# A change to a kernel

A Trainium2 kernel in raw Bass. Each change is traced through the code before it is run; then its result is given, and at the end why.

## The inputs

The reference program's inputs, by name, type and shape:

~~~text
L0_attn_resid: float32 [4, 1024, 1024]
L0_attn_Wq: float32 [1024, 1024]
L0_attn_Wk: float32 [1024, 256]
L0_attn_Wv: float32 [1024, 256]
L0_attn_Wo: float32 [1024, 1024]
L0_ffn_lora_A: float32 [8, 16, 1024]
L0_ffn_lora_B: float32 [8, 1024, 16]
L0_ffn_W: float32 [1024, 1024]
L0_ffn_bias: float32 [1024]
L0_ffn_lora_weights: float32 [8]
L0_c: float32 [4, 1024]
L0_wmod: float32 [1024, 6144]
~~~

## The kernel

This version passes the check below. Parts that the changes do not touch are left out, as marked.

~~~python
from contextlib import ExitStack
import concourse.bass as bass
from concourse import mybir
from concourse.alu_op_type import AluOpType as ALU
import math
import numpy as np
F32 = mybir.dt.float32
F32R = mybir.dt.float32r
BF16 = mybir.dt.bfloat16
ACT = mybir.ActivationFunctionType
AX = mybir.AxisListType
P = 128
B, T, D = 4, 1024, 1024
H, KV, DH = 32, 8, 32
G = H // KV
DC = D // P
TT = T // P
HALF = 512
NMOD = 6
NLORA, RANK = 8, 16
LORA_SCALE = 2.0
EPS = 1e-5
SM_SCALE = 1.0 / math.sqrt(DH)
MASKED = -1e30
MHI, MLO = 3 * DH, 3 * DH + 1
KS = MLO + 1
CHUNKS = [("k", 0), ("k", 1), ("v", 0), ("v", 1)] + [("q", g) for g in range(KV)]
NC = len(CHUNKS)
HB = 2 * B
NG = B * KV
ROPED = [c for c in range(NC) if CHUNKS[c][0] != "v"]
NRP = len(ROPED)
XB = 4
STAGES = 2
PPS, TPS, QF, QST = 3, 2, 2, 3
TURN_V = {3: 0, 4: 1}
TURN_H = {5: (0, 1), 6: (2, 3), 7: (4, 5), 8: (6, 7)}
HEADS_Q, HEADS_K = 2, 4
EXP_UNITS = []
for _hf in range(2):
    for _j in range(4 * _hf + 4):
        _lo = max(HALF * _hf, P * _j)
        _n = HALF * (_hf + 1) - _lo
        for _hs in ([(0, 1), (2, 3)] if _n > 256 else [(0, 1, 2, 3)]):
            EXP_UNITS.append((_hf, _j, _hs, _lo, _n))
NE = len(EXP_UNITS)
DIAGONAL = [u for u in range(NE) if EXP_UNITS[u][3] == P * EXP_UNITS[u][1]]
ND = len(DIAGONAL)
RING_UNITS = [u for u in range(NE) if EXP_UNITS[u][1] > 0]
NR = len(RING_UNITS)
TAIL_FROM = {0: 4, 1: 7}
QUADS = [[u for u in range(NE) if EXP_UNITS[u][:2] == k] for k in sorted(set(e[:2] for e in EXP_UNITS))]
NQ = len(QUADS)
QUAD_OF = {u: q for q in range(NQ) for u in QUADS[q]}
FIRST_OF = [min(u for u in range(NE) if EXP_UNITS[u][0] == hf) for hf in range(2)]
LAST_OF = [max(u for u in range(NE) if EXP_UNITS[u][0] == hf) for hf in range(2)]
FIRST_QUAD, LAST_QUAD = [QUAD_OF[u] for u in FIRST_OF], [3, NQ - 1]
TAIL = [[u for u in RING_UNITS if EXP_UNITS[u][0] == hf and EXP_UNITS[u][1] >= TAIL_FROM[hf]] for hf in range(2)]
POOL_ADDS = [u for u in RING_UNITS if u not in TAIL[0] + TAIL[1]]
NP = len(POOL_ADDS)
POOL_DONE = [sum(EXP_UNITS[u][0] <= hf for u in POOL_ADDS) for hf in range(2)]
MAX_UNITS = []
for _i in range(TT):
    _n = P * (_i + 1)
    for _lo in range(0, _n, HALF):
        _w = min(HALF, _n - _lo)
        _per = HALF // _w if _w in (P, 2 * P) else 1
        for _h in range(0, G, _per):
            MAX_UNITS.append((_i, _lo, _w, tuple(range(_h, _h + _per)), _lo + _w == _n))
NM = len(MAX_UNITS)
LARGE = 3.4028234e38
WIDE = [i for i in range(TT) if P * (i + 1) > HALF]
RING = 12
BATCH = 2
QS = 3
SS, MS = 2, 3
LAG = 2
SUM_AT = {1: 6, 0: 12}
AHEAD = 5
TURN_AT = 17
INV_AT = (9, 12, 15)
FETCH_AT, FIRST_AT, LORA_AT = (25, 2), (26, 3), (28, 13)
SCALE_AT, SPLIT_HI_AT, SPLIT_LO_AT, COEF_AT = (26, 12), (27, 10), (28, 3), (29, 10)
PARTS = [(2, 4), (3, 9), (4, 14), (5, 19)]
MOD_AT, MOD_OUT, MOD_IN = 3, 8, 13
QUARTER = D // 4
MAX_TICK = [m * NE // NM - AHEAD for m in range(NM)]
def group_steps(n):
    steps = []
    for u in range(NE):
        if n < NG:
            steps.append(("scores", n, u))
        for at, t in ((n + 1, u), (n + 2, u - NE)):
            if at < NG:
                steps += [("max", at, m) for m in range(NM) if MAX_TICK[m] == t]
        for hf in range(2):
            at = n - 1 if hf else n
            if u == SUM_AT[hf] and 0 <= at < NG:
                steps.append(("sum", at, hf))
        if n + 1 < NG and u == TURN_AT:
            steps.append(("turn", n + 1))
        if n % KV == 0 and 0 < n < NG and u in INV_AT:
            steps.append((("inv_in", "inv", "inv_out")[INV_AT.index(u)], n // KV - 1))
        for kind, at in (("fetch", FETCH_AT), ("first", FIRST_AT), ("scale", SCALE_AT), ("split_hi", SPLIT_HI_AT),
                         ("split_lo", SPLIT_LO_AT), ("lora", LORA_AT), ("coef", COEF_AT)):
            if (n, u) == at:
                steps.append((kind, 0))
        for i, (part, group) in enumerate(PARTS):
            if n == group and u in (MOD_AT, MOD_OUT, MOD_IN):
                steps.append(({MOD_AT: "mod", MOD_OUT: "mod_out", MOD_IN: "mod_in"}[u], i))
        at, v = (n, u - LAG) if u >= LAG else (n - 1, u - LAG + NE)
        if 0 <= at < NG and v == QUADS[QUAD_OF[v]][-1] and QUAD_OF[v] % BATCH == BATCH - 1:
            steps += [("values", at, q) for q in range(QUAD_OF[v] - BATCH + 1, QUAD_OF[v] + 1)]
    return steps
STEPS = [s for n in range(NG + 1) for s in group_steps(n)]
FIRST_MAXIMA = [(0, m) for m in range(NM)] + [(1, m) for m in range(NM) if MAX_TICK[m] < 0]
UNIT_AT = {}
for _c in range(1, NC):
    for _k in (range(1, DC - 1) if _c in (3, 4) else range(1, DC, 2)):
        if len(UNIT_AT) < len(FIRST_MAXIMA):
            UNIT_AT[len(UNIT_AT)] = (_c, _k)
assert len(UNIT_AT) == len(FIRST_MAXIMA)
TURN_FIRST = NM + 2
SMALL = [s for s in STEPS if s[0] in ("max", "turn", "sum", "mod")]
BANK = {s: i % MS for i, s in enumerate(SMALL)}
BEFORE = {s: SMALL[i - MS] if i >= MS else None for i, s in enumerate(SMALL)}
class Signal:
    def __init__(self, nc, ctx, name, per, step=1, start=0):
        self.sem, self.per, self.step, self.start = ctx.enter_context(nc.semaphore(name)), per, step, start
    def at(self, rnd, k):
        rnd, later = rnd if isinstance(rnd, tuple) else (rnd, 0)
        return rnd * (self.per * self.step) + (k + later * self.per) * self.step + self.start
class Count:
    def __init__(self, nc, ctx, name, step=1):
        self.sem, self.step = ctx.enter_context(nc.semaphore(name)), step
    def at(self, k):
        return k * self.step
class Early:
    def __init__(self, nc, ctx):
        def sb(name, shape, dt=F32):
            return ctx.enter_context(nc.sbuf_tensor(name, shape, dt))
        self.w_hi = sb("w_hi", [P, NC, DC, P], F32R)
        self.xt = [sb(f"x_in{i}", [P, D]) for i in range(XB)]
        with ExitStack() as before:
            self.wm0 = before.enter_context(nc.sbuf_tensor("wm0", [P, DC // 2, 4, HALF], F32))
        self.h0 = [sb("h_hi0", [P, DC, HALF], F32R), sb("h_lo0", [P, DC, HALF], F32R)]
        self.raw = [sb(f"w_raw{i}", [P, DC, P]) for i in range(STAGES)]
        self.hf = [sb(f"h_raw{i}", [P, HALF]) for i in range(TPS)]
class Shared:
    def __init__(self, nc, ctx):
        def sb(name, shape, dt=F32):
            return ctx.enter_context(nc.sbuf_tensor(name, shape, dt))
        q0, self.V, q1 = sb("q_stack0", [P, G, T], F32R), sb("v", [P, 2, TT, KV * DH]), sb("q_stack1", [P, G, T], F32R)
        self.qs, self.ks = [q0, q1], [sb(f"k_stack{i}", [P, T], F32R) for i in range(2)]
        self.maskS = sb("mask_q_k", [P, 2, G, P], BF16)[:, 0, :, :]
        self.identr = sb("ident_b", [P, 2, P], BF16)[:, 0, :]
        self.mhl = sb("neg_max_hilo", [P, P], F32R)[:, :]
        self.mrow = sb("neg_max_rows", [2 * G * TT, P], F32R)[:, :]
        self.negm = sb("neg_max", [P, 2, G, TT])[:, :, :, :]
        self.mfull = sb("neg_max_and_hi", [P, G * TT, 2])[:, :, :]
        def count(name, step=1):
            return Count(nc, ctx, name, step)
        self.s_st = [count(f"stack_loaded{i}", 16 * 6) for i in range(QS)]
        self.s_v = [count(f"v_loaded{i}", 16) for i in range(2)]
        self.s_p1, self.s_mx, self.s_mc, self.s_mh, self.s_ml, self.s_mt, self.s_me = (count(n) for n in (
            "max_scores", "max_taken", "max_joined", "max_hi", "max_lo", "max_turned", "max_rows"))
        self.s_mr = [count(f"max_stacked{i}", 32) for i in range(QS)]
        self.s_qs = [count(f"qk_stored{i}", 16) for i in range(QST)]
        self.s_vs = count("v_stored", 16)
        self.init = count("max_init")
def fetch_stack(sp, sh, qs, ks, qk_in, n):
    b, g, s = n // KV, n % KV, n % QS
    for row, part in enumerate((0, 0, 1)):
        sp.dma_start(qs[DH * row:DH * row + DH, :, :].bitcast(F32),
                     qk_in[b, HEADS_Q + g, part].rearrange("(h d) t -> d h t", d=DH)).then_inc(sh.s_st[s].sem, 16)
    for row, part in enumerate((0, 1, 0)):
        k = DH * (g % HEADS_K)
        sp.dma_start(ks[DH * row:DH * row + DH, :].bitcast(F32),
                     qk_in[b, g // HEADS_K, part, k:k + DH, :]).then_inc(sh.s_st[s].sem, 16)
def fetch_v(sp, sh, v_in, b):
    sp.dma_start(sh.V[:, b % 2, :, :], v_in[b].rearrange("(i p) d -> p i d", p=P)).then_inc(sh.s_v[b % 2].sem, 16)
def stack_rows(sp, sh, qs, n):
    sp.wait_ge(sh.s_me.sem, sh.s_me.at(n + 1))
    for i in range(2):
        sp.dma_start(qs[MHI + i:MHI + i + 1, :, :].rearrange("a h (i n) -> a (h i) n", n=P).bitcast(F32),
                     sh.mrow[G * TT * i:G * TT * (i + 1), :].bitcast(F32)).then_inc(sh.s_mr[n % QS].sem, 16)
def max_product(nc, sh, qs, ks, bank, m):
    i, lo, w, hs, diag = MAX_UNITS[m]
    dst = bank[:, 0:len(hs) * w].rearrange("p (h n) -> p h n", h=len(hs))
    first = diag and w == P
    if first:
        nc.tensor.matmul(dst[:, :, :], sh.identr, sh.maskS[:, 0:len(hs), :], start=True, stop=False)
    for a, h in enumerate(hs):
        last = nc.tensor.matmul(dst[:, a, :], qs[0:MHI, h, i * P:(i + 1) * P], ks[0:MHI, lo:lo + w],
                                start=not first and (a == 0 or not diag), stop=not diag or first and a == len(hs) - 1)
    if diag and not first:
        last = nc.tensor.matmul(dst[:, :, w - P:w], sh.identr, sh.maskS[:, 0:len(hs), :], start=False, stop=True)
    last.then_inc(sh.s_p1.sem, 1)
def max_reduce(nc, dve, sh, bank, n, m):
    i, lo, w, hs, diag = MAX_UNITS[m]
    dve.wait_ge(sh.s_p1.sem, sh.s_p1.at(NM * n + m + 1))
    if m == 0 and n:
        dve.wait_ge(sh.s_ml.sem, sh.s_ml.at(n))
    src = bank[:, 0:len(hs) * w].rearrange("p (h n) -> p h n", h=len(hs))
    nc.vector.tensor_reduce(sh.negm[:, lo // HALF, hs[0]:hs[-1] + 1, i:i + 1], src, AX.X, ALU.max,
                            negate=True).then_inc(sh.s_mx.sem, 1)
def max_split(nc, dve, sh, n):
    both = sh.negm.rearrange("p s h i -> p (h i) s")
    dve.wait_ge(sh.s_mx.sem, sh.s_mx.at(NM * (n + 1)))
    nc.vector.tensor_reduce(sh.mfull[:, :, 0:1], both, AX.X, ALU.min).then_inc(sh.s_mc.sem, 1)
    nc.vector.tensor_reduce(sh.mfull[:, :, 1:2].bitcast(F32R), both, AX.X, ALU.min, negate=True).then_inc(sh.s_mc.sem, 1)
    if n:
        dve.wait_ge(sh.s_mt.sem, sh.s_mt.at(n))
    nc.vector.tensor_reduce(sh.mhl[:, 0:G * TT].rearrange("p (c o) -> p c o", o=1), both, AX.X, ALU.min
                            ).then_inc(sh.s_mh.sem, 1)
    dve.wait_ge(sh.s_mc.sem, sh.s_mc.at(2 * n + 2))
    with nc.allow_low_precision(reason="the low half: two terms, rounded once"):
        nc.vector.tensor_reduce(sh.mhl[:, G * TT:2 * G * TT].rearrange("p (c o) -> p c o", o=1), sh.mfull, AX.X, ALU.add
                                ).then_inc(sh.s_ml.sem, 1)
def qkv(nc, early, sh, consts, x_in, wq_in, wk_in, wv_in, c_in, wmod_in, silu_cols, mod_cols, rope_in, qk_out, v_out):
    x_t = x_in.rearrange("b (t p) d -> (b t) p d", p=P)
    with ExitStack() as ctx:
        def sb(name, shape, dt=F32):
            return ctx.enter_context(nc.sbuf_tensor(name, shape, dt))
        with ExitStack() as before:
            wm1 = before.enter_context(nc.sbuf_tensor("wm1", [P, DC // 2, 4, HALF], F32))
        h1 = [sb("h_hi1", [P, DC, HALF], F32R)[:, :, :], sb("h_lo1", [P, DC, HALF], F32R)[:, :, :]]
        h = [[t[:, :, :] for t in early.h0], h1]
        w_lo_rows = sb("w_lo", [P, NC, DC, P], F32R)
        w = [[t[:, c, :, :] for c in range(NC)] for t in (early.w_hi, w_lo_rows)]
        wm = [(early.wm0, wm1)[k // 4][:, k % 4, :, :] for k in range(DC)]
        qst = [sb(f"roped_hilo{i}", [P, 2, HALF], F32R) for i in range(QST)]
        vst = sb("v_rows", [P, 4, P])
        crow, erow, srow = (qst[i][0:B, :, :].rearrange("p a n -> p (a n)").bitcast(F32) for i in range(3))
        mrows = vst[:, :, :].rearrange("p i d -> p (i d)")
        qf = [sb(f"proj_raw{i}", [P, HALF]) for i in range(QF)]
        qc, rot = sb("proj_cos", [P, HALF]), sb("proj_rot", [P, HALF])
        xt = early.xt
        rope = sb("rope", [P, 2, T])
        hf = early.hf
        stats, mv, sd = sb("stats", [P, 4, 12]), sb("mean_var", [P, 4, 2]), sb("std", [P, 4, 4])
        ident = consts[:, 0:P]
        raw = [t[:, :, :] for t in early.raw]
        pps = [ctx.enter_context(nc.psum_tensor(f"proj_ps{i}", [P, HALF], F32)) for i in range(PPS)]
        tps = [ctx.enter_context(nc.psum_tensor(f"turn_ps{i}", [P, HALF], F32)) for i in range(TPS)]
        vps = ctx.enter_context(nc.psum_tensor("v_ps", [P, HALF], F32))
        mps = ctx.enter_context(nc.psum_tensor("mod_ps", [P, HALF], F32))
        ups = ctx.enter_context(nc.psum_tensor("mod_turned", [P, HALF], F32))
        max_banks = [mps, ups] + tps
        def count(name, step=1):
            return Count(nc, ctx, name, step)
        s_x = [count(f"x_loaded{i}", 16) for i in range(XB)]
        s_raw = [count(f"w_loaded{i}", 16) for i in range(STAGES)]
        s_rope = count("rope_loaded", 16)
        s_bn, s_ag, s_ve, s_sd, s_rs, s_nb = (count(n) for n in (
            "bn_stats", "bn_aggr", "var_eps", "std_ready", "rstd_ready", "shift_ready"))
        s_xh, s_tp, s_hs, s_hh, s_hl = (count(n) for n in (
            "x_normed", "x_turned", "h_ready", "h_hi_ready", "h_lo_ready"))
        s_wh, s_wl = count("w_hi_ready"), count("w_lo_ready")
        s_pj, s_pe = count("projected"), count("proj_taken")
        s_rc, s_sh, s_rm, s_rp, s_rh, s_rl = (count(n) for n in (
            "cos_done", "rot_ready", "sin_done", "roped", "rope_hi", "rope_lo"))
        s_vt, s_vc = count("v_turned"), count("v_taken")
        s_qs, s_vs = sh.s_qs, sh.s_vs
        s_c, s_wm = count("c_loaded", 16), [count(f"wm_loaded{k}", 16) for k in range(DC)]
        s_ce, s_c1, s_cr, s_cs, s_ct, s_cz, s_cc = (count(n) for n in (
            "c_exp_done", "c_one_added", "c_divided", "silu_rows", "silu_turned", "silu_zeroed", "silu_ready"))
        s_ma, s_mr, s_mt, s_mc = (count(n) for n in ("mod_summed", "mod_taken", "mod_rows_turned", "mod_cols_ready"))
        block = ctx.enter_context(nc.Block())
        def roped(m, c):
            return NRP * m + ROPED.index(c)
        @block.sync
        def _(sp):
            def load_x(m):
                if m:
                    sp.wait_ge(s_tp.sem, s_tp.at(DC * m))
                for t in range(4):
                    sp.dma_start(xt[t][:, :], x_t[4 * m + t]).then_inc(s_x[t].sem, 16)
            def load_w(c):
                i = c % STAGES
                if c >= STAGES:
                    sp.wait_ge(s_wl.sem, s_wl.at(c - STAGES + 1))
                kind, n = CHUNKS[c]
                src = {"q": wq_in, "k": wk_in, "v": wv_in}[kind]
                sp.dma_start(raw[i],
                             src[:, n * P:(n + 1) * P].rearrange("(k p) n -> p k n", p=P)).then_inc(s_raw[i].sem, 16)
            def store_qk(m, c):
                kind, n = CHUNKS[c]
                r = roped(m, c)
                sp.wait_ge(s_rl.sem, s_rl.at(r + 1))
                sp.dma_start(qk_out[m // 2, n if kind == "k" else HEADS_Q + n, :, :,
                                    (m % 2) * HALF:(m % 2 + 1) * HALF].rearrange("a p n -> p a n"),
                             qst[r % QST][:, :, :].bitcast(F32)).then_inc(s_qs[r % QST].sem, 16)
            def store_v(m, c):
                n = CHUNKS[c][1]
                sp.wait_ge(s_vc.sem, s_vc.at(2 * m + n + 1))
                sp.dma_start(v_out[m // 2, (m % 2) * HALF:(m % 2 + 1) * HALF, n * P:(n + 1) * P].rearrange(
                    "(i p) d -> p i d", p=P), vst[:, :, :]).then_inc(s_vs.sem, 16)
            def load_wm(k):
                sp.dma_start(wm[k], wmod_in[k * P:(k + 1) * P, 0:4 * HALF].rearrange("p (q n) -> p q n", q=4)
                             ).then_inc(s_wm[k].sem, 16)
# ... lines 302 to 338 left out
        def _(act):
            def std(m):
                act.wait_ge(s_ve.sem, s_ve.at(m + 1))
                nc.scalar.activation(sd[:, :, 1:2], sd[:, :, 0:1], ACT.Sqrt).then_inc(s_sd.sem, 1)
            def norm(m, t):
                x = xt[t]
                act.wait_ge(s_nb.sem, s_nb.at(m + 1))
                nc.scalar.activation(x[:, :], x[:, :], ACT.Identity, scale=sd[:, t, 2:3], bias=sd[:, t, 3:4]
                                     ).then_inc(s_xh.sem, 1)
            def w_hi(c):
                i = c % STAGES
                act.wait_ge(s_raw[i].sem, s_raw[i].at(c // STAGES + 1))
                nc.scalar.activation(w[0][c], raw[i], ACT.Copy
                                     ).then_inc(s_wh.sem, 1)
            def h_hi(m, k):
                act.wait_ge(s_hs.sem, s_hs.at(DC * m + k + 1))
                if m >= 2 and k == 0:
                    act.wait_ge(s_pj.sem, s_pj.at(NC * (m - 1)))
                nc.scalar.activation(h[m % 2][0][:, k, :], hf[k % TPS][:, :], ACT.Copy).then_inc(s_hh.sem, 1)
            def take(m, c):
                e = NC * m + c
                act.wait_ge(s_pj.sem, s_pj.at(e + 1))
                if e >= QF:
                    m0, c0 = (e - QF) // NC, (e - QF) % NC
                    if CHUNKS[c0][0] == "v":
                        act.wait_ge(s_vt.sem, s_vt.at(2 * m0 + CHUNKS[c0][1] + 1))
                    else:
                        act.wait_ge(s_rc.sem, s_rc.at(roped(m0, c0) + 1))
                        act.wait_ge(s_sh.sem, s_sh.at(roped(m0, c0) + 1))
                nc.scalar.copy(qf[e % QF][:, :], pps[e % PPS][:, :]).then_inc(s_pe.sem, 1)
            def take_v(m, n):
                v = 2 * m + n
                act.wait_ge(s_vt.sem, s_vt.at(v + 1))
                if v:
                    act.wait_ge(s_vs.sem, s_vs.at(v))
                nc.scalar.copy(vst[:, :, :], vps[:, :].rearrange("p (i d) -> p i d", i=4)).then_inc(s_vc.sem, 1)
            def rope_hi(m, c):
                r = roped(m, c)
                act.wait_ge(s_rp.sem, s_rp.at(r + 1))
                nc.scalar.activation(qst[r % QST][:, 0, :], qst[r % QST][:, 1, :].bitcast(F32), ACT.Copy
                                     ).then_inc(s_rh.sem, 1)
# ... lines 380 to 420 left out
            def moments(m, t):
                dve.wait_ge(s_x[t].sem, s_x[t].at(m + 1))
                if m and t == 0:
                    dve.wait_ge(s_xh.sem, s_xh.at(4 * m))
                for d in range(2):
                    last = nc.vector.bn_stats(stats[:, t, 6 * d:6 * d + 6], xt[t][:, d * HALF:(d + 1) * HALF])
                last.then_inc(s_bn.sem, 1)
                dve.wait_ge(s_bn.sem, s_bn.at(4 * m + t + 1))
                nc.vector.bn_aggr(mv[:, t, :], stats[:, t, :]).then_inc(s_ag.sem, 1)
                if t == 3:
                    dve.wait_ge(s_ag.sem, s_ag.at(4 * m + 4))
                    nc.vector.tensor_scalar(sd[:, :, 0:1], mv[:, :, 1:2], EPS, None, ALU.add).then_inc(s_ve.sem, 1)
            def rstd(m):
                dve.wait_ge(s_sd.sem, s_sd.at(m + 1))
                nc.vector.reciprocal(sd[:, :, 2:3], sd[:, :, 1:2]).then_inc(s_rs.sem, 1)
                dve.wait_ge(s_rs.sem, s_rs.at(m + 1))
                nc.vector.scalar_tensor_tensor(out=sd[:, :, 3:4], in0=mv[:, :, 0:1], scalar=-1.0, in1=sd[:, :, 2:3],
                                               op0=ALU.mult, op1=ALU.mult).then_inc(s_nb.sem, 1)
            def modulate(m, k):
                n = DC * m + k
                dve.wait_ge(s_tp.sem, s_tp.at(n + 1))
                if n >= TPS:
                    dve.wait_ge(s_hl.sem, s_hl.at(n - TPS + 1))
                b = m // 2
                nc.vector.tensor_scalar(hf[n % TPS][:, :], tps[n % TPS][:, :],
                                        mod_cols[:, k, 0, b:b + 1], mod_cols[:, k, 1, b:b + 1],
                                        ALU.mult, ALU.add).then_inc(s_hs.sem, 1)
# ... lines 448 to 514 left out
            def w_lo(c):
                i = c % STAGES
                pool.wait_ge(s_wh.sem, s_wh.at(c + 1))
                nc.gpsimd.tensor_tensor(w[1][c], raw[i], w[0][c].bitcast(F32), ALU.subtract).then_inc(s_wl.sem, 1)
            def h_lo(m, k):
                pool.wait_ge(s_hh.sem, s_hh.at(DC * m + k + 1))
                nc.gpsimd.tensor_tensor(h[m % 2][1][:, k, :], hf[k % TPS][:, :], h[m % 2][0][:, k, :].bitcast(F32),
                                        ALU.subtract).then_inc(s_hl.sem, 1)
            def rope_lo(m, c):
                r = roped(m, c)
                pool.wait_ge(s_rh.sem, s_rh.at(r + 1))
                lo = qst[r % QST][:, 1, :]
                nc.gpsimd.tensor_tensor(lo, lo.bitcast(F32), qst[r % QST][:, 0, :].bitcast(F32), ALU.subtract
                                        ).then_inc(s_rl.sem, 1)
# ... lines 529 to 552 left out
            def turn_h(m, k):
                n = DC * m + k
                if k == 0:
                    pe.wait_ge(s_xh.sem, s_xh.at(4 * (m + 1)))
                if n >= TPS:
                    pe.wait_ge(s_hs.sem, s_hs.at(n - TPS + 1))
                for t in range(4):
                    last = nc.tensor.transpose(tps[n % TPS][:, t * P:(t + 1) * P],
                                               xt[t][:, k * P:(k + 1) * P], ident)
                last.then_inc(s_tp.sem, 1)
# ... lines 563 to 592 left out
            def turn_v(m, n):
                v, e = 2 * m + n, NC * m + 2 + n
                pe.wait_ge(s_pe.sem, s_pe.at(e + 1))
                if v:
                    pe.wait_ge(s_vc.sem, s_vc.at(v))
                for i in range(4):
                    last = nc.tensor.transpose(vps[:, i * P:(i + 1) * P], qf[e % QF][:, i * P:(i + 1) * P], ident)
                last.then_inc(s_vt.sem, 1)
# ... lines 601 to 627 left out
def attention(nc, sh, consts, qk_in, v_in, wmod_in, silu_cols, mod_cols, modv, pre, cs, wo_in, la_in, lb_in, lw_in, s_pre, ctx_out, sums_out, inv_t):
    with ExitStack() as ctx:
        def sb(name, shape, dt=F32):
            return ctx.enter_context(nc.sbuf_tensor(name, shape, dt))
        qs = sh.qs + [sb("q_stack2", [P, G, T], F32R)]
        ks = sh.ks + [sb("k_stack2", [P, T], F32R)]
        V = sh.V
# ... lines 635 to 645 left out
        sc = [ctx.enter_context(nc.psum_tensor(f"scores{i}", [P, 2 * HALF], F32)) for i in range(SS)]
        mp = [ctx.enter_context(nc.psum_tensor(f"scores_q{i}", [P, HALF], F32)) for i in range(MS)]
        cps = ctx.enter_context(nc.psum_tensor("ctx_ps", [P, HALF], F32))
        def count(name, step=1):
            return Count(nc, ctx, name, step)
# ... lines 651 to 662 left out
        def ring_place(g, u):
            r = NR * g + RING_UNITS.index(u)
            before = r - RING
            return r % RING, None if before < 0 else (before // NR, RING_UNITS[before % NR])
        def probs(g, u):
            hf, j, hs, lo, n = EXP_UNITS[u]
            if j == 0:
                return acc[:, g % 2, hf, hs[0]:hs[-1] + 1, :]
            v = ring[:, ring_place(g, u)[0], :]
            if n > 256:
                return v.rearrange("p (h n) -> p h n", h=2)[:, :, 0:n]
            return v[:, 0:G * n].rearrange("p (h n) -> p h n", h=G)
        def scores_of(n, u):
            w, t = EXP_UNITS[u][4], sc[(NE * n + u) % SS]
            return (t[:, :].rearrange("p (h n) -> p h n", h=2)[:, :, 0:w] if w > 256
                    else t[:, 0:G * w].rearrange("p (h n) -> p h n", h=G))
        def wait_bank(pe, step):
            before = BEFORE[step]
            if before is None:
                return
            if before[0] == "max":
                pe.wait_ge(s_mx.sem, s_mx.at(NM * before[1] + before[2] + 1))
            elif before[0] == "mod":
                pe.wait_ge(s_mo.sem, s_mo.at(before[1] + 1))
            elif before[0] == "turn":
                pe.wait_ge(s_me.sem, s_me.at(before[1] + 1))
            else:
                pe.wait_ge(s_st2.sem, s_st2.at(2 * before[1] + before[2] + 1))
        @block.sync
        def _(sp):
            def load_v(b):
                if b >= 2:
                    sp.wait_ge(s_pv.sem, s_pv.at(NQ * KV * (b - 1)))
                sp.wait_ge(sh.s_vs.sem, sh.s_vs.at(4 * (b + 1)))
                fetch_v(sp, sh, v_in, b)
            def load_stack(n):
                if n >= QS:
                    sp.wait_ge(s_p2.sem, s_p2.at(NE * (n - QS + 1)))
                if n % KV == 0:
                    for i in range(QST):
                        sp.wait_ge(sh.s_qs[i].sem, sh.s_qs[i].at(len([r for r in range(2 * (n // KV + 1) * NRP) if r % QST == i])))
                fetch_stack(sp, sh, qs[n % QS], ks[n % QS], qk_in, n)
            def store_ctx(n, hf):
                sp.wait_ge(s_ce.sem, s_ce.at(2 * n + hf + 1))
                sp.dma_start(ctx_out[n // KV, n % KV, :, hf * HALF:(hf + 1) * HALF], cf[:, hf, :]).then_inc(s_co[hf].sem, 16)
            def store_sums(n, hf):
                sp.wait_ge(s_st2.sem, s_st2.at(2 * n + hf + 1))
                sp.dma_start(sums_out[n // KV, n % KV, :, hf * HALF:(hf + 1) * HALF], cn[0:P:DH, hf, :]
                             ).then_inc(s_so[hf].sem, 16)
            def load_part(i):
                if i:
                    sp.wait_ge(s_md.sem, s_md.at(i))
                part = PARTS[i][0]
                sp.dma_start(wm, wmod_in[:, part * D:(part + 1) * D].rearrange("(k p) n -> p k n", p=P)
                             ).then_inc(s_wm.sem, 16)
            def store_part(i):
                sp.wait_ge(s_mo.sem, s_mo.at(i + 1))
                for q in range(4):
                    at = PARTS[i][0] * D + q * QUARTER
                    sp.dma_start(modv[:, at:at + QUARTER], mrow4[DH * q:DH * q + B]).then_inc(s_ms.sem, 16)
            def load_cols(i):
                part = PARTS[i][0]
                if part in (3, 4):
                    sp.wait_ge(s_ms.sem, s_ms.at(i + 1))
                    for b in range(B):
                        sp.dma_start(mod_cols[:, :, 6 - part, b:b + 1],
                                     modv[b, part * D:(part + 1) * D].rearrange("(k p a) -> p k a", p=P, a=1),
                                     allow_slow_non_contiguous=True).then_inc(s_mq.sem, 16)
            def flat(t, b):
                return t[b].rearrange("k h t -> (k h t)").rearrange("(p n) -> p n", p=P)
            def load_sums(b):
                for hf in range(2):
                    sp.wait_ge(s_so[hf].sem, s_so[hf].at(KV * (b + 1)))
                if b:
                    sp.wait_ge(s_is.sem, s_is.at(b))
                sp.dma_start(inv, flat(sums_out, b)).then_inc(s_il.sem, 16)
            def store_inv(b):
                sp.wait_ge(s_iv.sem, s_iv.at(b + 1))
                sp.dma_start(flat(inv_t, b), inv).then_inc(s_is.sem, 16)
            def fetch_weights():
                sp.wait_ge(s_md.sem, s_md.at(len(PARTS)))
                sp.dma_start(pre[:, 0:DC, :], wo_in.rearrange("(k p) n -> p k n", p=P)).then_inc(s_pre[0], 16)
            def fetch_first():
                sp.wait_ge(s_is.sem, s_is.at(B - 1))
                sp.wait_ge(s_ms.sem, s_ms.at(len(PARTS)))
                sp.dma_start(pre[:, DC, :].rearrange("p (k n) -> p k n", k=DC),
                             ctx_out[0, :, :, 0:P].rearrange("k p n -> p k n")).then_inc(s_pre[1], 16)
                for h in range(G):
                    sp.dma_start(pre[DH * h:DH * (h + 1), DC + 1, :].rearrange("p (k n) -> p k n", k=DC),
                                 inv_t[0:1, :, h, 0:P].broadcast_to([DH, KV, P])).then_inc(s_pre[1], 16)
            for step in STEPS:
                kind, n = step[0], step[1]
                if kind == "scores" and step[2] == 0:
                    if n + 2 < NG:
                        load_stack(n + 2)
                    if n == 1:
# ... lines 759 to 792 left out
            for hf in range(2):
                sp.wait_ge(s_co[hf].sem, s_co[hf].at(NG))
                sp.wait_ge(s_so[hf].sem, s_so[hf].at(NG))
        @block.scalar
        def _(act):
            def exp(n, u):
                hf, j, hs, lo, w = EXP_UNITS[u]
                if u in DIAGONAL:
                    act.wait_ge(s_dm.sem, s_dm.at(ND * n + DIAGONAL.index(u) + 1))
                else:
                    act.wait_ge(s_p2.sem, s_p2.at(NE * n + u + 1))
                if j == 0:
                    if n >= 2:
                        act.wait_ge(s_sm.sem, s_sm.at(2 * (n - 2) + hf + 1))
                else:
                    place, before = ring_place(n, u)
                    if n == 0 and place == 0 and not before:
# ... lines 810 to 812 left out
                    if before:
                        act.wait_ge(s_pv.sem, s_pv.at(NQ * before[0] + QUAD_OF[before[1]] + 1))
                        if before[1] in TAIL[0] + TAIL[1] or before[0] == NG - 1:
                            act.wait_ge(s_sm.sem, s_sm.at(2 * before[0] + EXP_UNITS[before[1]][0] + 1))
                        else:
                            act.wait_ge(s_ap.sem, s_ap.at(NP * before[0] + POOL_ADDS.index(before[1]) + 1))
                p, src = probs(n, u), scores_of(n, u)
                if w == P:
                    nc.scalar.activation(p, src, ACT.Exp, scale=SM_SCALE).then_inc(s_ex.sem, 2)
                else:
                    per = len(hs) // 2
                    for a in range(2):
                        nc.scalar.activation(p[:, a * per:(a + 1) * per, :], src[:, a * per:(a + 1) * per, :], ACT.Exp,
                                             scale=SM_SCALE).then_inc(s_ex.sem, 1)
            def take_ctx(n, hf):
                act.wait_ge(s_pv.sem, s_pv.at(NQ * n + LAST_QUAD[hf] + 1))
                if n:
                    act.wait_ge(s_co[hf].sem, s_co[hf].at(n))
                nc.scalar.copy(cf[:, hf, :], cps[:, :]).then_inc(s_ce.sem, 1)
            def take_sums(n, hf):
                act.wait_ge(s_sm.sem, s_sm.at(2 * n + hf + 1))
                if n:
                    act.wait_ge(s_so[hf].sem, s_so[hf].at(n))
                nc.scalar.copy(cn[:, hf, :], mp[BANK[("sum", n, hf)]][:, :]).then_inc(s_st2.sem, 1)
            def take_turned(n):
                act.wait_ge(s_mt.sem, s_mt.at(n + 1))
                if n:
                    before = (n - 1) % QS
                    act.wait_ge(s_mr[before].sem, s_mr[before].at((n - 1) // QS + 1))
                nc.scalar.activation(mrow, mp[BANK[("turn", n)]][0:2 * G * TT, 0:P], ACT.Copy
                                     ).then_inc(s_me.sem, 1)
            def first_hi():
                act.wait_ge(s_fc.sem, s_fc.at(1))
                nc.scalar.activation(cs[0][:, :, :], pre[:, DC, :].rearrange("p (k n) -> p k n", k=DC), ACT.Copy
                                     ).then_inc(s_fh.sem, 1)
# ... lines 848 to 865 left out
        def _(dve):
            nc.vector.memset(ones[:, :], 1.0).then_inc(init.sem, 1)
            def mask_diagonal(n, u):
                at, heads = scores_of(n, u)[:, :, 0:P], len(EXP_UNITS[u][2])
                dve.wait_ge(s_p2.sem, s_p2.at(NE * n + u + 1))
                nc.vector.tensor_tensor(at, at, consts[:, 2 * P:3 * P].rearrange("p (a n) -> p a n", a=1).broadcast_to([P, heads, P]),
                                        ALU.add).then_inc(s_dm.sem, 1)
            def mod_rows(i):
# ... lines 874 to 878 left out
                if part in (2, 5):
# ... lines 880 to 885 left out
                    nc.vector.scalar_tensor_tensor(out=mrow4, in0=high, scalar=-1.0, in1=mag,
                                                   op0=ALU.add, op1=ALU.mult).then_inc(s_mo.sem, 1)
                else:
                    nc.vector.tensor_scalar(mrow4, row, 1.0 if part == 4 else 0.0, None, ALU.add
                                            ).then_inc(s_mo.sem, 1)
            for step in STEPS:
# ... lines 892 to 904 left out
        def _(pool):
            nc.gpsimd.memset(ks[2][MHI:MHI + DH, :].bitcast(F32), 1.0).then_inc(init.sem, 1)
            def add(n, u):
                hf, j, hs, lo, w = EXP_UNITS[u]
                place = POOL_ADDS.index(u)
                same = [p for p in range(place) if EXP_UNITS[POOL_ADDS[p]][0] == hf and set(EXP_UNITS[POOL_ADDS[p]][2]) & set(hs)]
                pool.wait_ge(s_ex.sem, s_ex.at(NE * n + u + 1))
                pool.wait_ge(s_pv.sem, s_pv.at(NQ * n + FIRST_QUAD[hf] + 1))
                if same:
                    pool.wait_ge(s_ap.sem, s_ap.at(NP * n + same[-1] + 1))
                a = acc[:, n % 2, hf, hs[0]:hs[-1] + 1, lo - hf * HALF:HALF]
                nc.gpsimd.tensor_tensor(a, a, probs(n, u), ALU.add).then_inc(s_ap.sem, 1)
            def first_scale():
                pool.wait_ge(s_pre[1], 16 * (1 + G))
                nc.gpsimd.tensor_tensor(pre[:, DC, :], pre[:, DC, :], pre[:, DC + 1, :], ALU.mult).then_inc(s_fc.sem, 1)
            def first_lo():
                pool.wait_ge(s_fh.sem, s_fh.at(1))
                nc.gpsimd.tensor_tensor(cs[1][:, :, :], pre[:, DC, :].rearrange("p (k n) -> p k n", k=DC),
                                        cs[0][:, :, :].bitcast(F32), ALU.subtract).then_inc(s_pre[2], 1)
            for step in STEPS:
                if step[0] == "values" and step[1] < NG - 1:
                    for u in QUADS[step[2]]:
                        if u in POOL_ADDS:
# ... lines 928 to 933 left out
        def _(pe):
            pe.wait_ge(init.sem, 2)
            def scores(n, u):
                hf, j, hs, lo, w = EXP_UNITS[u]
                at = NE * n + u
                if u == 0:
                    pe.wait_ge(s_mr[n % QS].sem, s_mr[n % QS].at(n // QS + 1))
                per = 1 if w > 256 else HALF // w
                o = [sc[at % SS][:, a * HALF:a * HALF + per * w].rearrange("p (h n) -> p h n", h=per)
                     for a in range(len(hs) // per)]
# ... lines 944 to 950 left out
            def max_scores(n, m):
                if m == 0:
                    pe.wait_ge(s_st[n % QS].sem, s_st[n % QS].at(n // QS + 1))
                wait_bank(pe, ("max", n, m))
                max_product(nc, sh, qs[n % QS], ks[n % QS], mp[BANK[("max", n, m)]], m)
            def values(n, q):
# ... lines 957 to 969 left out
                last.then_inc(s_pv.sem, 1)
                if n == NG - 1:
                    last_sums(q)
            def last_sums(q):
                hf, j, hs, lo, w = EXP_UNITS[QUADS[q][0]]
                n, step = NG - 1, ("sum", NG - 1, hf)
                if j == 0:
                    wait_bank(pe, step)
                for u in QUADS[q]:
                    p = probs(n, u)
                    for a, h in enumerate(EXP_UNITS[u][2]):
                        last = nc.tensor.matmul(mp[BANK[step]][DH * h:DH * (h + 1), lo - hf * HALF:HALF], ones[:, :], p[:, a, :],
                                                start=(j == 0), stop=(j == 4 * hf + 3))
                if q == LAST_QUAD[hf]:
                    last.then_inc(s_sm.sem, 1)
            def turn(n):
                pe.wait_ge(s_ml.sem, s_ml.at(n + 1))
                wait_bank(pe, ("turn", n))
                nc.tensor.transpose(mp[BANK[("turn", n)]][:, 0:P], mhl.bitcast(F32), ident).then_inc(s_mt.sem, 1)
# ... lines 989 to 1001 left out
            def mod(i):
                wait_bank(pe, ("mod", i))
                pe.wait_ge(s_wm.sem, s_wm.at(i + 1))
                for k in range(DC):
                    for q in range(4):
                        last = nc.tensor.matmul(mp[BANK[("mod", i)]][DH * q:DH * (q + 1), 0:QUARTER], silu_cols[:, k, :],
                                                wm[:, k, q * QUARTER:(q + 1) * QUARTER], start=(k == 0), stop=(k == DC - 1))
                last.then_inc(s_md.sem, 1)
            for step in STEPS:
# ... lines 1011 to 1017 left out
                elif kind == "values":
                    values(n, step[2])
                elif kind == "sum" and n < NG - 1:
                    sums(n, step[2])
                elif kind == "turn":
                    turn(n)
def linear_half(nc, consts, x_in, pre, cs0, s_pre, wt_in, bias_in, modv, mod_cols, ctx_in, sums_in, inv_t, out):
    NT = B * TT
    x_t = x_in.rearrange("b (t p) d -> (b t) p d", p=P)
    out_t = out.rearrange("b (t p) d -> (b t) p d", p=P)
    XR = 4
    with ExitStack() as ctx:
        def sb(name, shape, dt=F32):
            return ctx.enter_context(nc.sbuf_tensor(name, shape, dt))
# ... lines 1032 to 1048 left out
        po = [ctx.enter_context(nc.psum_tensor(f"po{i}", [P, HALF], F32)) for i in range(2)]
        pf = [ctx.enter_context(nc.psum_tensor(f"pf{i}", [P, HALF], F32)) for i in range(2)]
        pt = [ctx.enter_context(nc.psum_tensor(f"pt{i}", [P, HALF], F32)) for i in range(2)]
        pw = [ctx.enter_context(nc.psum_tensor(f"pw{i}", [P, HALF], F32)) for i in range(2)]
        xh = xm
        def sig(name, per, step=1):
            return Signal(nc, ctx, name, per, step)
        passed_dve = ctx.enter_context(nc.semaphore("passed_dve2"))
        p_sum = ctx.enter_context(nc.semaphore("prep_sums"))
        p_wt = [ctx.enter_context(nc.semaphore(f"prep_wt{c}")) for c in range(DC)]
        p_hi, p_lo, p_lp, p_wa, p_eh, p_el, p_inv, p_put = (ctx.enter_context(nc.semaphore(n)) for n in (
# ... lines 1060 to 1075 left out
        LORA = [pf, pw, pt, pf, pw, pt, pf, pw]
        LORA_BEFORE = [None, None, None, 0, 1, 2, 3, 4]
        def steps(eng, tile, prologue):
            prologue()
            with eng.Fori(0, B - 1) as b:
                for t in range(TT):
                    tile(b * TT + t, b, t, False)
            for t in range(TT):
                tile((B - 1) * TT + t, B - 1, t, True)
        @block.sync
        def _(sp):
            def load_x(i, slot, rnd):
                sp.wait_ge(s_pre[0], 16)
                sp.dma_start(xr[slot], x_t[bass.ds(i, 1)].rearrange("a p d -> (a p) d")).then_inc(s_x[slot].sem, 16)
            def load_ctx(i, b, t, cf=cf, ri=ri):
                if not isinstance(b, int):
                    sp.wait_ge(s_pre[0], 16)
                sp.dma_start(cf, ctx_in[bass.ds(b, 1), :, :, t * P:(t + 1) * P].rearrange("a k p n -> p (a k) n")
                             ).then_inc(s_c.sem, 16)
                for h in range(G):
                    sp.dma_start(ri[DH * h:DH * (h + 1), :, :],
                                 inv_t[bass.ds(b, 1), :, h, t * P:(t + 1) * P].broadcast_to([DH, KV, P])
                                 ).then_inc(s_c.sem, 16)
            def load_ga(b):
                sp.wait_ge(s_pre[0], 16)
                sp.dma_start(ga[:, :], modv[bass.ds(b, 1), 2 * D:3 * D].broadcast_to([P, D])).then_inc(s_ga.sem, 16)
            def load_gb(b):
                sp.wait_ge(s_pre[0], 16)
                sp.dma_start(gb, modv[bass.ds(b, 1), 5 * D:6 * D].broadcast_to([P, D])).then_inc(s_gb.sem, 16)
                sp.dma_start(gbias, bias_in.rearrange("(a n) -> a n", a=1).broadcast_to([P, D])).then_inc(s_gb.sem, 16)
# ... lines 1106 to 1146 left out
            def ctx_hi(i, slot, cf=cf):
                act.wait_ge(s_cm.sem, s_cm.at(i, 1))
                nc.scalar.activation(cs[slot][0][:, :, :], cf, ACT.Copy).then_inc(s_ch.sem, 1)
            def normalize(i, slot):
                act.wait_ge(s_ve.sem, s_ve.at(i, 1))
                nc.scalar.activation(sd[:, 1:2], sd[:, 0:1], ACT.Sqrt).then_inc(s_sd.sem, 1)
                act.wait_ge(s_nb.sem, s_nb.at(i, 1))
                nc.scalar.activation(xn[:, :], xr[slot], ACT.Identity, scale=sd[:, 2:3], bias=sd[:, 3:4]
                                     ).then_inc(s_xh.sem, 1)
            def wo_hi(c):
                nc.scalar.activation(wo[0][:, c, :], pre[:, c, :], ACT.Copy).then_inc(p_hi, 1)
            def we_hi(c):
                act.wait_ge(p_wa, 2 * c + 2)
                nc.scalar.activation(we[0][:, c, :], pre[:, c, :], ACT.Copy).then_inc(p_eh, 1)
            def prologue():
                act.wait_ge(s_pre[0], 16)
                for c in range(DC):
                    wo_hi(c)
                ctx_hi(1, 1, cf1)
                for c in range(3):
                    we_hi(c)
                normalize(0, 0)
                for c in range(3, DC):
                    we_hi(c)
            def tile(i, b, t, last):
                for h in range(2):
                    act.wait_ge(s_hf.sem, s_hf.at(i, h + 1))
                    nc.scalar.activation(hs[0][:, 4 * h:4 * h + 4, :],
                                         xh[:, h * HALF:(h + 1) * HALF].rearrange("p (k n) -> p k n", k=4), ACT.Copy
                                         ).then_inc(s_hh.sem, 1)
                if not (last and t + 2 >= TT):
                    act.wait_ge(s_wo.sem, s_wo.at(i, 2))
                    ctx_hi(i + 2, t % 2)
                if not (last and t + 1 >= TT):
                    act.wait_ge(s_ht.sem, s_ht.at(i, 2))
                    normalize(i + 1, (t + 1) % XR)
            steps(act, tile, prologue)
        @block.vector
        def _(dve):
            def set_mod(b):
                nc.vector.tensor_copy(cur[:, :, :], mod_cols[:, :, 2:4, bass.ds(b, 1)].rearrange(
                    "p k c a -> p k (c a)")).then_inc(s_cur.sem, 1)
                dve.wait_ge(s_cur.sem, s_cur.at(b, 1))
# ... lines 1190 to 1212 left out
            def s_x_at(i, slot):
                return s_x[slot].at((i - slot) // XR, 1) if isinstance(i, int) else 4 * (i - slot) + 16
            def wo_lo(c):
                dve.wait_ge(p_hi, c + 1)
                nc.vector.tensor_tensor(wo[1][:, c, :], pre[:, c, :], wo[0][:, c, :].bitcast(F32), ALU.subtract
                                        ).then_inc(p_lo, 1)
            def add_lora(c):
                dve.wait_ge(p_wt[c], 16)
                for h in range(2):
                    part = pre[:, c, h * HALF:(h + 1) * HALF]
                    dve.wait_ge(p_lp, 2 * c + h + 1)
                    nc.vector.tensor_tensor(part, LORA[c][h][:, :], part, ALU.add).then_inc(p_wa, 1)
            def prologue():
                for c in range(DC):
                    wo_lo(c)
                dve.wait_ge(p_sum, 16)
                nc.vector.reciprocal(inv, inv).then_inc(p_inv, 1)
                set_mod(0)
                for c in range(3):
                    add_lora(c)
                residual(0, 0, 0, True)
                for c in range(3, DC):
                    add_lora(c)
# ... lines 1236 to 1259 left out
            def ctx_scale(i, cf=cf, ri=ri):
                pool.wait_ge(s_c.sem, s_c.at(i, 1))
                nc.gpsimd.tensor_tensor(cf, cf, ri, ALU.mult).then_inc(s_cm.sem, 1)
            def ctx_lo(i, slot, cf=cf):
                pool.wait_ge(s_ch.sem, s_ch.at(i, 1))
                nc.gpsimd.tensor_tensor(cs[slot][1][:, :, :], cf, cs[slot][0][:, :, :].bitcast(F32),
                                        ALU.subtract).then_inc(s_cl.sem, 1)
            def set_gbias(b):
                pool.wait_ge(s_gb.sem, s_gb.at(b, 1))
                nc.gpsimd.tensor_tensor(gbias, gbias, gb, ALU.mult).then_inc(s_gm.sem, 1)
                pool.wait_ge(s_gm.sem, s_gm.at(b, 1))
            def we_lo(c):
                pool.wait_ge(p_eh, c + 1)
                op = nc.gpsimd.tensor_tensor(we[1][:, c, :], pre[:, c, :], we[0][:, c, :].bitcast(F32), ALU.subtract)
                op.then_inc(p_el, 1)
            def prologue():
                pool.wait_ge(p_lo, DC)
                ctx_scale(1, cf1, ri1)
                ctx_lo(1, 1, cf1)
                for c in range(DC):
                    we_lo(c)
                pool.wait_ge(p_el, DC)
                nc.gpsimd.memset(prime[:, :], 0.0).then_inc(s_pf.sem, 2)
# ... lines 1283 to 1304 left out
            def out_proj(i, slot):
                pe.wait_ge(s_cl.sem, s_cl.at(i, 1))
                for h in range(2):
                    for k in range(DC):
                        for n, (a, w) in enumerate(((0, 0), (0, 1), (1, 0))):
                            last = nc.tensor.matmul(po[h][:, :], cs[slot][a][:, k, :], wo[w][:, k, h * HALF:(h + 1) * HALF],
                                                    start=(k == 0 and n == 0), stop=(k == DC - 1 and n == 2))
                    last.then_inc(s_wo.sem, 1)
            def lora(c):
                if LORA_BEFORE[c] is not None:
                    pe.wait_ge(p_wa, 2 * LORA_BEFORE[c] + 2)
                for h in range(2):
                    nc.tensor.matmul(LORA[c][h][:, :], la[:, c * P:(c + 1) * P], lb[:, h * HALF:(h + 1) * HALF],
                                     start=True, stop=True).then_inc(p_lp, 1)
            def first_half(h):
                for k in range(DC):
                    if h == 0:
                        pe.wait_ge(p_lo, k + 1)
                    for n, (a, w) in enumerate(((0, 0), (0, 1), (1, 0))):
                        last = nc.tensor.matmul(po[h][:, :], cs[0][a][:, k, :], wo[w][:, k, h * HALF:(h + 1) * HALF],
                                                start=(k == 0 and n == 0), stop=(k == DC - 1 and n == 2))
                last.then_inc(s_wo.sem, 1)
            def prologue():
                pe.wait_ge(s_pre[3], 48)
                pe.wait_ge(s_pre[4], 1)
                for c in range(3):
                    lora(c)
                pe.wait_ge(s_pre[2], 1)
                first_half(0)
                first_half(1)
                for c in range(3, DC):
                    lora(c)
                pe.wait_ge(p_wa, 2 * 5 + 2)
# ... lines 1338 to 1356 left out
def build(nc, x, wq, wk, wv, wo, la, lb, w, bias, lw, c, wmod, const, rope, out):
    modv = nc.dram_tensor("modv", [B, NMOD * D], F32).ap()
    qk_t = nc.dram_tensor("qk_t", [B, HEADS_Q + KV, 2, P, T], F32).ap()
    v_t = nc.dram_tensor("v_t", [B, T, KV * DH], F32).ap()
    ctx_t = nc.dram_tensor("ctx_t", [B, KV, P, T], F32).ap()
    sums_t = nc.dram_tensor("sums_t", [B, KV, G, T], F32).ap()
    inv_t = nc.dram_tensor("inv_t", [B, KV, G, T], F32).ap()
    with ExitStack() as ctx:
        consts = ctx.enter_context(nc.sbuf_tensor("consts", [P, 3 * P], F32))
        mod_cols = ctx.enter_context(nc.sbuf_tensor("mod_cols", [P, DC, 4, B], F32))
        silu_cols = ctx.enter_context(nc.sbuf_tensor("silu_cols", [P, DC, DH], F32))
        s_k = ctx.enter_context(nc.semaphore("consts_loaded"))
        with nc.Block() as block:
            @block.sync
            def _(sp):
                sp.dma_start(consts[:, :], const).then_inc(s_k, 16)
                sp.wait_ge(s_k, 16)
        with ExitStack() as first:
            early = Early(nc, first)
        pre = ctx.enter_context(nc.sbuf_tensor("prefetched", [P, DC + 2, D], F32))
        cs = [ctx.enter_context(nc.sbuf_tensor(f"ctx_{n}0", [P, DC, P], F32R)) for n in ("hi", "lo")]
        s_pre = [ctx.enter_context(nc.semaphore(n)) for n in ("wo_fetched", "first_ctx_fetched", "first_ctx_ready",  "lora_fetched", "lora_a_scaled")]
# ... lines 1379 to 1403 left out
_INS = ["L0_attn_resid", "L0_attn_Wq", "L0_attn_Wk", "L0_attn_Wv", "L0_attn_Wo", "L0_ffn_lora_A", "L0_ffn_lora_B",
        "L0_ffn_W", "L0_ffn_bias", "L0_ffn_lora_weights", "L0_c", "L0_wmod"]
def kernel(**inputs):
# ... lines 1407 to 1415 left out
    args = [nc.dram_tensor(n, a.shape, mybir.dt.from_np(a.dtype), kind="ExternalInput").ap() for n, a in arrays.items()]
    args.append(nc.dram_tensor("out", (B, T, D), F32, kind="ExternalOutput").ap())
# ... lines 1418 to 1421 left out
~~~

## The check

Each version is built for the chip and then run in the instruction-level simulator with its race detector on. The run must end, and the outputs must be finite and agree with the reference within bounds. A version can fail by a data race, a semaphore race, a deadlock, NaN or inf, wrong values, a read of memory that it has not written, or a refusal by the build. The simulator fills memory that was never written with NaN and refuses most reads of bytes that still belong to an earlier tile.

## Change 1, to the kernel above

~~~diff
--- before.py
+++ after.py
@@ -75,7 +75,8 @@
 QS = 3
 SS, MS = 2, 3
 LAG = 2
-SUM_AT = {1: 6, 0: 12}
+SUM_AT = {1: 9, 0: 16}
+SUM_AT_LAST = {1: 6, 0: 12}
 AHEAD = 5
 TURN_AT = 17
 INV_AT = (9, 12, 15)
@@ -95,7 +96,7 @@
                 steps += [("max", at, m) for m in range(NM) if MAX_TICK[m] == t]
         for hf in range(2):
             at = n - 1 if hf else n
-            if u == SUM_AT[hf] and 0 <= at < NG:
+            if u == (SUM_AT if n < NG - 1 else SUM_AT_LAST)[hf] and 0 <= at < NG:
                 steps.append(("sum", at, hf))
         if n + 1 < NG and u == TURN_AT:
             steps.append(("turn", n + 1))
~~~

### Trace

1. Hunk one: `SUM_AT` becomes `{1: 9, 0: 16}` and `SUM_AT_LAST = {1: 6, 0: 12}` is new. Hunk two: `group_steps` uses `SUM_AT` for n < NG-1 = 31, and the old ticks for n = 31 and 32. This moves the ("sum", …) entries in STEPS, and so the order in `SMALL`, `BANK` and `BEFORE` for `mp[0..2]`. It also moves the increments of `s_sm`, `s_st2` and `s_so`, and when `acc`, ring slots and `cn` are used. No shape, allocation or instruction changes.

2. Tables by hand. EXP_UNITS: hf0 is u0..5; hf1 is u6..19; NE=20. Quads: q0=[0,1], q1=[2,3], q2=[4], q3=[5], q4=[6,7], …, q9=[16,17], q10=[18], q11=[19]. Values steps fall at u=5, 7, 11, 15, 19, and q10/q11 at u=1 of the next group. MAX_UNITS total 1+2+4+4+5+6+8+8=38.

3. sum(n-1,1) at group n, u=9 follows values(n-1,10) and values(n-1,11) at u=1, the first of which also triggers the last Pool add. sum(n,0) at u=16 follows values q2/q3 at u=7, so adds of units 2..5 are already in Pool's program. The `sums` body is left out, but its inputs only become available earlier relative to it.

4. Does a later sum block the ring? NR=16, RING=12. TAIL[1]=[19], ring index 15; its slot is rewritten by index 11 of the next group, u=15. `exp(n,15)` waits for `s_sm.at(2*before[0] + ... + 1)`, that is sum(n-1,1), which PE issues at u=9 before scores(n,15). Six ticks remain. Units in POOL_ADDS wait for `s_ap`, not for the sum. No cycle, and the overwrite stays guarded.

5. Is `acc[:, g % 2]` overwritten too early? `exp(n,0)` waits for sum(n-2,0), group n-2 u=16; `exp(n,6)` waits for sum(n-2,1), group n-1 u=9. Both precede on PE, and the wait is explicit.

6. Order of increments. Sums alternate (n-1,1), (n,0) for n ≤ 30. Group 31 issues (30,1) at u=6, while `last_sums` finishes (31,0) at u=7. So `s_sm` reaches 62 for (30,1) and 63 for (31,0), as the formulas expect. With tick 9 there the pair would have swapped; `SUM_AT_LAST` prevents that.

7. Banks, middle trip. Around u=15..19 of group n, SMALL reads m0 m1 | m2 m3 sum(n,0) | m4 m5 turn(n+1) | m6 m7 | m8, with maxima of n+2. turn's BEFORE is sum(n,0), so PE at u=17 waits for `s_st2`. Can ACT get there? It needs exp(n,16), whose scores PE issued at u=16, the DVE mask after them, and the slot of unit 2, freed by quad 1 at u=5 and its Pool add. Nothing needs a later PE step. m8 waits for `s_me` of turn(n+1), issued two ticks earlier; that take needs only an older `s_mr`. Closed.

8. Banks, last trip. n=30 has no maxima for 32, so SMALL ends max(31,36), max(31,37), sum(30,0), turn(31), sum(30,1), sum(31,0), sum(31,1). `last_sums` opens sum(31,0) at u=5, before sum(30,1) at u=6; its wait is `s_st2` at 61, met by the group-30 copy. sum(30,1) waits for max(31,37), and sum(31,1) for turn(31). The three use distinct banks, so the early write overwrites nothing live and clears no other group's written-bits.

9. First trip: sum(0,0) is at u=16, and at=-1 is filtered. Mod steps at u=3 and turns at u=17 keep the same count of preceding entries, so their banks do not shift.

10. Inverses: does `inv_in` at u=9 meet the moved sum? For n=8, `load_sums(0)` waits for `s_so[1]` at 8 stores, including sum(7,1), now also u=9. `group_steps` appends the sum before inv_in, so a store at the sum step is issued first on SP. The SP dispatch is partly left out. DVE's inverse at u=12 lies after everything PE needs for sum(7,1). The Trainium skill's DMA page says only the full completion count means data landed; `take_sums` waits for the previous `s_so[hf]`, so one store per semaphore is in flight and the count is exact.

11. Weighing: no printed line gives a fault. The riskiest new points are the same-tick store and reload at u=9, closed by the append order with `s_so[hf].at(KV * (b + 1))`, and the final groups' early bank, closed by `SUM_AT_LAST` and `wait_bank`. The forecast is a pass, with some doubt left for the hidden dispatch lines.

Verdict before the run: it passes the check (chance of passing: 91 in 100).

### Result

The version passed the check. It also gave the right result on a Trainium2 chip.

## Why change 1 passed

A near version failed with a data race:

~~~text
PsumBankConflict: PSUM bank conflict (core 0): PE WRITE(scores_q1) and the earlier Activation READ(scores_q1) both use PSUM bank 5, partitions 0-31, and nothing orders them: the earlier instruction is Activation instruction #1672 and engine PE is only synchronized with Activation instructions through #1666.
Prior Instruction I-9993 : ACT TensorCopy wait:S[sums_stored1]>=480 out=[dt.float32@prob_sums_set+512:[[1024, 128], [1, 512]]] in=[dt.float32@scores_q1_set:[[512, 128], [1, 512]]]  update:S[sums_taken]++1
[cut]
~~~

From that version to this one:

~~~diff
--- before.py
+++ after.py
@@ -77,4 +77,5 @@
 LAG = 2
 SUM_AT = {1: 9, 0: 16}
+SUM_AT_LAST = {1: 6, 0: 12}
 AHEAD = 5
 TURN_AT = 17
@@ -96,5 +97,5 @@
         for hf in range(2):
             at = n - 1 if hf else n
-            if u == SUM_AT[hf] and 0 <= at < NG:
+            if u == (SUM_AT if n < NG - 1 else SUM_AT_LAST)[hf] and 0 <= at < NG:
                 steps.append(("sum", at, hf))
         if n + 1 < NG and u == TURN_AT:
~~~

The weak point is group 31. There `last_sums` builds sum(31,0) inside the values steps and signals `s_sm` at u=7, when quads 2 and 3 are done. `take_sums(30,1)` waits for `s_sm.at(2 * n + hf + 1)`, a count of 62. It holds only if sum(30,1) is the 62nd increment. `SUM_AT_LAST = {1: 6, 0: 12}` puts it at u=6, before u=7.

The near version kept u=9. By the code, sum(31,0) then makes the 62nd increment, so ACT may read sum(30,1)'s bank before PE has written it. The message fits: the ACT copy waits for `sums_stored1` at 480 = 16·30, which is hf=1, n=30, and reads `scores_q1`. SMALL has 1267 entries; sum(30,1) is index 1264, and 1264 % 3 = 1. The PE instruction is not printed, but is likely sum(30,1)'s matmul. Its bank wait names max(31,37), not that ACT read. Banks and `BEFORE` for these entries are the same in both versions; what differs is the ticks of the last sums, and with them the order of increments on `s_sm`. The rule is the code's counting: a count identifies a sum only if PE signals in the order the formula assumes. The simulator and the chip run passed.

The trace in hindsight. Step 6 decided it: "With tick 9 there the pair would have swapped". The near version's message bears that out. Step 7 is short by one entry: "| m6 m7 | m8" leaves out m9, since `MAX_TICK` is -1 for both m=8 and m=9; u=19 holds two maxima, and m8's predecessor is still the turn. Step 4's "Units in POOL_ADDS wait for `s_ap`, not for the sum" is false in group 31: there `before[0] == NG - 1` makes exp(31,16) to exp(31,19), which reuse the slots of units 2 to 5, wait for `s_sm` at 63; this is harmless, since `last_sums` signals sum(31,0) at u=7. Step 11 says "the final groups' early bank, closed by `SUM_AT_LAST`": the end of SMALL has the same banks and predecessors without that line; what it closes is the order of increments on `s_sm`. The counts 61, 62 and 63, the ring distance of six ticks and the eight stores recount correctly. Steps 3 and 10 leaned on left-out dispatch and on the `sums` body; the pass leaves no failure there in this version.

To carry over. When a step is moved in a schedule and its consumer waits on a shared running count, check the special last group too, where another routine signals the same semaphore at its own tick; the increments must still come in the order the count formula assumes.
